# A change to a kernel

A Trainium2 kernel in raw Bass. Each change is traced through the code before it is run; then its result is given, and at the end why.

## The inputs

From the reference program:

~~~python
kernel_name = 'mk_seq_postln_d2_jaxref_r4_7f6b8a'
~~~

The reference program's inputs, by name, type and shape:

~~~text
L0_attn_x: float32 [2, 1024, 512]
L0_attn_wq: float32 [512, 512]
L0_attn_wk: float32 [512, 512]
L0_attn_wv: float32 [512, 512]
L0_attn_wo: float32 [512, 512]
L0_attn_lambda_q1: float32 [16]
L0_attn_lambda_k1: float32 [16]
L0_attn_lambda_q2: float32 [16]
L0_attn_lambda_k2: float32 [16]
L0_attn_subln_w: float32 [32]
L0_ffn_gate_w: int32 [2048, 512]
L0_ffn_gate_scale: float32 [2048]
L0_ffn_up_w: int32 [2048, 512]
L0_ffn_up_scale: float32 [2048]
L0_ffn_down_w: int32 [512, 2048]
L0_ffn_down_scale: float32 [512]
L1_attn_Wq: float32 [512, 512]
L1_attn_Wk: float32 [128, 512]
L1_attn_Wv: float32 [128, 512]
L1_attn_Wo: float32 [512, 512]
L1_attn_lambda_q1: float32 [16]
L1_attn_lambda_k1: float32 [16]
L1_attn_lambda_q2: float32 [16]
L1_attn_lambda_k2: float32 [16]
L1_attn_ln_w: float32 [32]
L1_ffn_weight: float32 [512, 512]
L1_ffn_scale_weight: float32 [512]
L1_ffn_bias: float32 [512]
~~~

## The kernel

This version passes the check below. Parts that the changes do not touch are left out, as marked.

~~~python
import math
from contextlib import ExitStack
import concourse.bass as bass
from concourse import mybir
F32 = mybir.dt.float32
BF16 = mybir.dt.bfloat16
I32 = mybir.dt.int32
F32R = mybir.dt.float32r
ALU = mybir.AluOpType
ACT = mybir.ActivationFunctionType
AX = mybir.AxisListType
ds = bass.ds
P = 128
B, T, D = 2, 1024, 512
TOK = B * T
KD = D // P
CH = 512
NCH = TOK // CH
NT = TOK // P
HD = 16
VD = 2 * HD
# ... lines 22 to 25 left out
FT = FFN // P
# ... lines 27 to 32 left out
KT = T // P
QC = T // CH
QPC = CH // P
HEADS = B * NH
SBUF_ALIGN = 32
GT = 2
GROUPS = FT // GT
# ... lines 40 to 47 left out
PRING = 4
RING = 4
SCORE_BANKS = 3
# ... lines 51 to 56 left out
class Layer:
    def __init__(self, name, k_dims, v_dims, causal, pattern, first_pairs, copied_after):
# ... lines 59 to 64 left out
        self.tile = [(c, m) for c in range(NCH) for m in (early if c else tiles)]
        self.steps = [(qc, kt, max(0, kt - QPC * qc) * P if causal else 0)
                      for qc in range(QC) for kt in range(QPC * (qc + 1) if causal else KT)]
        self.pairs = []
        for qt in range(KT):
            keys = (qt + 1) * P if causal else T
            for kc in range(-(-keys // CH)):
                self.pairs.append((qt, kc, min(CH, keys - kc * CH), causal and kc == qt // QPC))
        self.masking = [u for u, x in enumerate(self.pairs) if x[3]]
        self.qc_last = [max(s for s, x in enumerate(self.steps) if x[0] == qc) for qc in range(QC)]
# ... lines 75 to 78 left out
        self.filled_at, self.bank_at = {}, {}
        bank = fills = 0
        for item in self.items:
            if item[0] == "pair":
                self.bank_at["maxima", *item[1:], 0], self.bank_at["maxima", *item[1:], 1] = bank, bank + 1
                fills += 1
                self.filled_at["maxima", *item[1:], 0] = self.filled_at["maxima", *item[1:], 1] = fills
                bank += 2
            elif item[0] in ("maxima", "shift", "turn"):
                fills += 1
                self.bank_at[item], self.filled_at[item] = bank, fills
                bank += 1
    def projections(self):
        MT = self.q_tiles + self.k_tiles
        work = []
        for c in range(NCH):
# ... lines 95 to 97 left out
        out, at, shift_at = [], 0, None
# ... lines 99 to 109 left out
    def heads(self):
        S, U = len(self.steps), len(self.pairs)
        done = {"score": [SUM_LAG] * 2, "maxima": [self.first_pairs] * 2, "sum": 0, "shift": 1}
# ... lines 113 to 118 left out
        for _ in range(HEADS):
            for what in self.pattern:
# ... lines 121 to 129 left out
                elif what == "T" and turns:
                    out.append(("turn", *turns.pop(0)))
                elif what == "W":
                    n, s = divmod(done["sum"], S)
                    out.append(("sum", n, s))
                    done["sum"] += 1
                    if s in self.qc_last:
                        turns.append((n, self.qc_last.index(s)))
        return out + [("turn", *t) for t in turns]
    def masked_before(self, n, u):
        at = self.masking.index(u)
        return (n, self.masking[at - 1]) if at else (n - 1, self.masking[-1])
    def v_column(self, n):
        tile = (n // NH) * KT
        col = (n % NH) * VD if self.v_dims == D else ((n % NH) // (NH // KV_HEADS)) * VD
# ... lines 145 to 154 stand in the diff
        self.offset = -(-nc.sbuf_base // SBUF_ALIGN) * SBUF_ALIGN
        self.whole = ctx.enter_context(nc.sbuf_tensor(name, [P, size], F32))
    def taken_by(self, user, shape, dtype, at=0):
        return self.nc.alloc_sbuf_tensor_at(f"{self.name}_{user}", shape, dtype, offset=self.offset + 4 * at)
class Split:
    def __init__(self, hi, lo):
        self.hi, self.lo = hi, lo
    def __getitem__(self, at):
        return Split(self.hi[at], self.lo[at])
def product(pe, out, terms, start=True, stop=True):
    passes = [x for lhs, rhs in terms for x in ((lhs.hi, rhs.hi), (lhs.hi, rhs.lo), (lhs.lo, rhs.hi))]
    for i, (lhs, rhs) in enumerate(passes):
        last = pe.matmul(out, lhs, rhs, start=start and i == 0, stop=stop and i == len(passes) - 1)
    return last
def wait_from_first(engine, semaphore, count):
    if not isinstance(count, int) or count > 0:
        engine.wait_ge(semaphore, count)
def attention_phase(nc, L, xT, q_parts_d, k_parts_d, v_sb, attn_area, w_first, neg_lambda, C, early_q, early_k, loads, w_d=None,
                    x_stage=None, xT_d=None):
    S, U, KH, MT = len(L.steps), len(L.pairs), L.k_heads, L.q_tiles + L.k_tiles
    PAIRS = HEADS // 2
    widths = [D, L.k_dims, L.v_dims]
    first_load = xT_d is not None
    attn = attn_area.whole
    with ExitStack() as ctx:
        sb = lambda n, s, d: ctx.enter_context(nc.sbuf_tensor(f"{L.name}_{n}", s, d))
        ps = lambda n, s, d: ctx.enter_context(nc.psum_tensor(f"{L.name}_{n}", s, d))
        sem = lambda n: ctx.enter_context(nc.semaphore(f"{L.name}_{n}"))
        w_at = [KD * sum(widths[:i]) for i in range(3)]
        staged = [attn_area.whole[:, w_first + at:w_first + at + KD * x].rearrange("p (k n) -> p k n", k=KD)
                  for at, x in zip(w_at, widths)]
        w_area = Area(ctx, nc, f"{L.name}_w_hi", max(KD * sum(widths), PRING * 2 * CH + CH + 2 * QPC * VD))
        w = [Split(w_area.taken_by(f"w{n}", [P, KD, x], F32R, at),
                   attn_area.taken_by(f"{L.name}_w{n}_lo", [P, KD, x], F32R, w_first + at))
             for n, at, x in zip("qkv", w_at, widths)]
        part = [[sb(f"part{r}{i}", [P, CH], F32R) for i in range(PARTS)] for r in range(PART_BUFFERS)]
        q = [early_q] + [xT.hi[:, 2 * (i % 2):2 * (i % 2) + 2, (i // 2) * T:(i // 2 + 1) * T] for i in range(PAIR_RING)]
        k = [early_k] + [xT.lo[:, 2 * (i % 2):2 * (i % 2) + KH, (i // 2) * T:(i // 2 + 1) * T] for i in range(PAIR_RING)]
        prob = [w_area.taken_by(f"prob{i}", [P, 2, CH], F32, i * 2 * CH) for i in range(PRING)]
        sums = w_area.taken_by("sums", [P, CH], F32, PRING * 2 * CH)
        half = w_area.taken_by("half", [P, QPC, 2, VD], F32, PRING * 2 * CH + CH)
        ones_rows = attn_area.taken_by(f"{L.name}_ones_rows", [2, T], F32R, NT * D - T)
        ones = sb("ones", [P, VD], F32)
        maxima = sb("maxima", [P, 2, 2 * KT, 2], F32)
        shift = sb("shift", [P, 2 * KT], F32)
        shift_rows = [sb(f"shift_rows{i}", [2 * KT, P], F32R) for i in range(2)]
        if L.causal:
            masked_scores = [sb(f"masked_scores{i}", [P, CH], BF16) for i in range(2)]
            mask, mask_made = sb("mask", [P, CH], F32), sem("mask_made")
        recip = sb("recip", [P, QPC, 2, 1], F32)
        p_work = ps("p_work", [P, WORK_BANKS, CH], F32)
        p_score, p_out = p_work[:, 0:SCORE_BANKS, :], p_work[:, SCORE_BANKS, :]
        p_ring = ps("p_ring", [P, RING, CH], F32)
        w_in = x_in = 3 * [None]
        if first_load:
            w_in, x_in = [None, sem("w_in1"), sem("w_in2")], [None] + [sem(f"x_in{c}") for c in range(1, NCH)]
# ... lines 211 to 218 left out
        scored, exped, masked, summed, out_copied = (sem("scored"), sem("exped"), sem("masked"), sem("summed"),
                                                     sem("out_copied"))
        filled, freed = sem("filled"), sem("freed")
# ... lines 222 to 224 left out
        block = ctx.enter_context(nc.Block())
        jobs = [(staged[0][:, i, :], w[0][:, i, :], None) for i in range(KD)]
        if first_load:
            jobs += [(x_stage[:, i, 0:CH], xT[:, i, 0:CH], None) for i in range(KD)]
# ... lines 229 to 236 left out
        def diagonal(s):
            qc, kt, _ = L.steps[s]
            return L.causal and kt >= QPC * qc
        def selected(n, s):
            return n * sum(diagonal(i) for i in range(S)) + sum(diagonal(i) for i in range(s + 1))
        @block.sync
        def _(sp):
            def load(p):
# ... lines 245 to 250 left out
                else:
                    wait_stored(QC * MT)
                    sp.wait_ge(v_done, NT // B * ((i - 1) // 2 + 1))
                for sub in range(2):
                    for at in range(len(Q_PART)):
                        rows = slice(HALF * sub + at * HD, HALF * sub + (at + 1) * HD)
                        kept = slice(Q_PART[at] * HD, (Q_PART[at] + 1) * HD)
# ... lines 258 to 260 left out
                        kept = slice(K_PART[at] * HD, (K_PART[at] + 1) * HD)
                        heads = slice(first, first + 3, 2) if KH == 2 else slice(p, p + 1)
# ... lines 263 to 277 left out
            def load_x(c):
                cols = slice(c * CH, (c + 1) * CH)
# ... lines 280 to 319 left out
        def _(pool):
            pool.memset(ones_rows[:, :].bitcast(F32), 1.0).then_inc(ready, 1)
            if L.causal:
                pool.memset(mask[:, :], 0.0).then_inc(mask_made, 1)
                pool.wait_ge(mask_made, 1)
                pool.affine_select(out=mask[:, CH - P:CH], in_=mask[:, CH - P:CH], compare_op=ALU.is_ge, fill=MASKED,
                                   base=0, pattern=[[-1, P]], channel_multiplier=1).then_inc(mask_made, 1)
            if first_load:
                for c in range(1, NCH):
                    pool.wait_ge(x_in[c], 16)
                    for i in range(KD):
                        at = (slice(None), i, slice(c * CH, (c + 1) * CH))
                        pool.tensor_copy(xT.hi[at], x_stage[at]).then_inc(pool_hi, 1)
                        pool.wait_ge(pool_hi, (c - 1) * KD + i + 1)
                        pool.tensor_tensor(xT.lo[at], x_stage[at], xT.hi[at], ALU.subtract).then_inc(pool_lo, 1)
            for n in range(HEADS):
                for s in range(S):
                    if diagonal(s):
                        off = L.steps[s][2]
                        part = prob[(n * S + s) % PRING][:, :, off:off + P]
# ... lines 340 to 348 left out
        def _(pe):
# ... lines 350 to 352 left out
            def pair(n, u, subs=(0, 1)):
# ... lines 354 to 357 left out
                for sub in subs:
                    take_bank(("maxima", n, u, max(subs)))
                    rows = slice(HALF * sub, HALF * sub + SROWS)
                    filling = pe.matmul(p_ring[:, L.bank_at["maxima", n, u, sub] % RING, 0:keys],
                                        q[i][rows, n % 2, qt * P:(qt + 1) * P],
                                        k[i][rows, L.k_head(n), kc * CH:kc * CH + keys], start=True, stop=True)
                filling.then_inc(filled, 1)
            def turn_shift(n):
                pe.wait_ge(shift_made, n + 1)
                take_bank(("shift", n))
                pe.matmul(p_ring[0:2 * KT, L.bank_at["shift", n] % RING, 0:P], shift[:, :], C.ident[:, :], start=True,
                          stop=True).then_inc(filled, 1)
            def score(n, s, sub):
                qc, kt, off = L.steps[s]
# ... lines 372 to 378 left out
                rows = slice(HALF * sub, HALF * sub + FROWS)
                pe.matmul(p_score[:, at % SCORE_BANKS, off:CH], k[i][rows, L.k_head(n), kt * P:(kt + 1) * P],
                          q[i][rows, n % 2, qc * CH + off:(qc + 1) * CH], start=True, stop=True).then_inc(scored, 1)
            def sum_up(n, s):
                qc, kt, off = L.steps[s]
                step = n * S + s
                first, final = kt == 0, s == L.qc_last[qc]
                if step == 0:
                    pe.wait_ge(v_kept, NT)
                if first and n + qc:
                    pe.wait_ge(out_copied, QC * n + qc)
# ... lines 390 to 394 left out
                v = v_sb[:, (tile + kt) * L.v_dims + col:(tile + kt) * L.v_dims + col + VD]
                for sub in range(2):
                    for i, lhs in enumerate((v, ones[:, :])):
                        r0 = (2 * sub + i) * VD
                        summing = pe.matmul(p_out[r0:r0 + VD, off:CH], lhs, prob[step % PRING][:, sub, off:CH],
                                            start=first, stop=final)
                summing.then_inc(summed, 1)
            def turn(n, qc):
                pe.wait_ge(out_copied, QC * n + qc + 1)
                take_bank(("turn", n, qc))
                for i in range(QPC):
                    turning = pe.transpose(p_ring[:, L.bank_at["turn", n, qc] % RING, i * P:(i + 1) * P],
                                           sums[:, i * P:(i + 1) * P], C.ident[:, :])
                turning.then_inc(filled, 1)
            def wait_work_bank(*item):
                ahead = L.work_ahead[item]
                if ahead and ahead[0] == "unit":
                    pe.wait_ge(part_lo, ahead[1] + 1)
                elif ahead:
                    pe.wait_ge(v_kept, ahead[1] + 1)
            def unit(u):
                c, m = L.tile[u]
                if u == 0:
                    pe.wait_ge(split_lo, qk_jobs)
# ... lines 419 to 424 left out
                product(pe, p_work[:, L.work_at["unit", u], :],
                        [(lhs[:, i, mm * P:(mm + 1) * P], xT[:, i, c * CH:(c + 1) * CH]) for i in range(KD)]
                        ).then_inc(qk_done, 1)
            def values(t):
# ... lines 429 to 431 left out
                product(pe, p_work[:, L.work_at["values", t], 0:L.v_dims],
                        [(xT[:, i, t * P:(t + 1) * P], w[2][:, i, :]) for i in range(KD)]).then_inc(v_done, 1)
            pe.wait_ge(ready, 3)
            for what, *at in L.items:
# ... lines 436 to 444 left out
                    score(*at)
                elif what == "sum":
                    sum_up(*at)
                elif what == "turn":
                    turn(*at)
                else:
                    turn_shift(*at)
        @block.scalar
        def _(act):
            def copy_out(n, qc):
                act.wait_ge(summed, n * S + L.qc_last[qc] + 1)
                if n + qc:
                    before = ("turn", n, qc - 1) if qc else ("turn", n - 1, QC - 1)
                    act.wait_ge(filled, L.filled_at[before])
                act.activation(sums[:, :], p_out[:, :], ACT.Copy).then_inc(out_copied, 1)
            def exp(n, s, sub):
                qc, kt, off = L.steps[s]
                step = n * S + s
                at = 2 * step + sub
                act.wait_ge(scored, at + 1)
                if step >= PRING:
                    act.wait_ge(summed, step - PRING + 1)
                act.activation(prob[step % PRING][:, sub, off:CH], p_score[:, at % SCORE_BANKS, off:CH], ACT.Exp,
                               scale=HD ** -0.5).then_inc(exped, 1)
            for i, (src, to, came) in enumerate(jobs):
                if came:
                    act.wait_ge(came, 16)
                act.activation(to.hi, src, ACT.Copy).then_inc(split_hi, 1)
            for what, *at in L.items:
                if what == "unit":
# ... lines 475 to 478 left out
                    act.activation(part[u % PART_BUFFERS][0][:, :], p_work[:, L.work_at["unit", u], :], ACT.Copy
                                   ).then_inc(part_hi, 1)
                elif what == "values":
                    t = at[0]
                    act.wait_ge(v_done, t + 1)
                    act.activation(v_sb[:, t * L.v_dims:(t + 1) * L.v_dims], p_work[:, L.work_at["values", t], 0:L.v_dims], ACT.Copy
                                   ).then_inc(v_kept, 1)
            copies = {}
            for n in range(HEADS):
                for qc, s in enumerate(L.qc_last):
                    at = 2 * (n * S + s) + 1 + L.copied_after[qc]
                    copies.setdefault(min(at, 2 * HEADS * S - 1), []).append((n, qc))
# ... lines 491 to 495 left out
        def _(dve):
            def reduce(n, u, subs=(0, 1)):
# ... lines 498 to 500 left out
                for sub in subs:
                    dve.wait_ge(filled, L.filled_at["maxima", n, u, sub])
                    to = maxima[:, n % 2, sub * KT + qt, kc:kc + 1]
                    scores = p_ring[:, L.bank_at["maxima", n, u, sub] % RING, 0:keys]
                    if masking:
                        if (n, u, sub) == (0, L.masking[0], 0):
                            dve.wait_ge(mask_made, 2)
                        before = (n, u) > (0, L.masking[0]) and L.masked_before(n, u)
                        if before:
                            dve.wait_ge(freed, L.bank_at["maxima", before[0], before[1], sub] + 1)
                        dve.tensor_tensor_reduce(masked_scores[sub][:, 0:keys], scores, mask[:, CH - keys:CH], 1.0, MASKED,
                                                 ALU.add, ALU.max, to).then_inc(freed, 1)
                    else:
                        dve.tensor_reduce(to, scores, AX.X, ALU.max).then_inc(freed, 1)
            def make_shift(n):
                dve.wait_ge(freed, max(L.bank_at["maxima", n, U - 1, sub] for sub in range(2)) + 1)
                if n:
                    dve.wait_ge(filled, L.filled_at["shift", n - 1])
                dve.tensor_reduce(shift[:, :], maxima[:, n % 2, :, :], AX.X, ALU.max, negate=True).then_inc(shift_made, 1)
            def copy_shift(n):
                turned = p_ring[0:2 * KT, L.bank_at["shift", n] % RING, 0:P]
                dve.wait_ge(filled, L.filled_at["shift", n])
                if n:
                    dve.wait_ge(shift_in, 64 * n)
                dve.tensor_copy(shift_rows[0][:, :], turned).then_inc(shift_copied, 1)
                dve.wait_ge(shift_copied, 2 * n + 1)
                dve.tensor_tensor(shift_rows[1][:, :], turned, shift_rows[0][:, :], ALU.subtract
# ... lines 528 to 530 left out
            def keep(n, qc):
                kept, bank = QC * n + qc, L.bank_at["turn", n, qc]
                dve.wait_ge(filled, L.filled_at["turn", n, qc])
# ... lines 534 to 536 left out
                dve.reciprocal(recip[:, :, :, 0], cols[:, :, :, VD]).then_inc(out_recip, 1)
                dve.wait_ge(out_recip, kept + 1)
                dve.tensor_tensor(half[:, :, :, :], cols[:, :, :, 0:VD], recip[:, :, :, :].to_broadcast([P, QPC, 2, VD]),
                                  ALU.mult).then_inc(freed, 1)
                dve.wait_ge(freed, bank + 1)
                tiles = attn[:, :].rearrange("p (t c) -> p t c", c=D)
                tile = (n // NH) * KT + qc * QPC
                to = tiles[:, tile:tile + QPC, (n % NH) * VD:(n % NH + 1) * VD]
                dve.scalar_tensor_tensor(
                    out=to, in0=half[:, :, 1, :], scalar=neg_lambda, in1=half[:, :, 0, :],
                    op0=ALU.mult, op1=ALU.add).then_inc(out_kept, 1)
# ... lines 548 to 550 left out
            for i, (src, to, _) in enumerate(jobs):
                dve.wait_ge(split_hi, i + 1)
                dve.tensor_tensor(to.lo, src, to.hi, ALU.subtract).then_inc(split_lo, 1)
            for what, *at in L.items:
                if what == "unit":
                    u = at[0]
                    dve.wait_ge(part_hi, u + 1)
                    dve.tensor_tensor(part[u % PART_BUFFERS][1][:, :], p_work[:, L.work_at["unit", u], :],
                                      part[u % PART_BUFFERS][0][:, :], ALU.subtract).then_inc(part_lo, 1)
# ... lines 560 to 572 left out
    def step(i, par, live=lambda t: True):
# ... lines 574 to 584 left out
def mix_phase(nc, name, attn, wo_area, norm_w, x, xT, C, loads, convert=None):
    with ExitStack() as ctx:
        sb = lambda n, s, d: ctx.enter_context(nc.sbuf_tensor(f"{name}_{n}", s, d))
        ps = lambda n, s, d: ctx.enter_context(nc.psum_tensor(f"{name}_{n}", s, d))
        sem = lambda n: ctx.enter_context(nc.semaphore(f"{name}_{n}"))
# ... lines 590 to 598 left out
        stats = sb("stats", [P, 6], F32)
        mv = sb("mv", [P, 2], F32)
# ... lines 601 to 604 left out
        p_yT = ps("p_yT", [P, 2, KD, P], F32)
# ... lines 606 to 608 left out
        turned, turned_hi, turned_lo, projected = sem("turned"), sem("turned_hi"), sem("turned_lo"), sem("projected")
        added, stat1, stat2, std_done, rstd_done, offset_done, y_done = (
            sem("added"), sem("stat1"), sem("stat2"), sem("std_done"), sem("rstd_done"), sem("offset_done"),
            sem("y_done"))
        y_turned, y_hi, y_lo = sem("y_turned"), sem("y_hi"), sem("y_lo")
# ... lines 614 to 623 left out
        def _(dve):
            def invert(t, par):
# ... lines 626 to 629 left out
                wait_from_first(dve, turned, t - 1)
                dve.tensor_tensor(normed[par][:, :].rearrange("p (h w) -> p h w", w=VD),
                                  attn[:, ds(t * D, D)].rearrange("p (h w) -> p h w", w=VD),
                                  inv_rms[:, :].unsqueeze(2).to_broadcast([P, NH, VD]), ALU.mult).then_inc(scaled, 1)
            def scalars(t, par):
                dve.wait_ge(std_done, t + 1)
                wait_from_first(dve, y_done, t)
                dve.reciprocal(rstd[:, :], std[:, :]).then_inc(rstd_done, 1)
                dve.wait_ge(rstd_done, t + 1)
                dve.scalar_tensor_tensor(out=offset[:, :], in0=mv[:, 0:1], scalar=-1.0, in1=rstd[:, :],
                                         op0=ALU.mult, op1=ALU.mult).then_inc(offset_done, 1)
            def rest_of_turned(t, par):
                dve.wait_ge(turned_hi, t + 1)
                wait_from_first(dve, projected, t - 1)
                dve.tensor_tensor(normed_T[par].lo[:, :, :], p_nT[:, par, :, :], normed_T[par].hi[:, :, :],
                                  ALU.subtract).then_inc(turned_lo, 1)
            def rest_of_y(t, par):
                dve.wait_ge(y_hi, t + 1)
                dve.tensor_tensor(xT.lo[:, :, ds(t * P, P)], p_yT[:, par, :, :], xT.hi[:, :, ds(t * P, P)],
                                  ALU.subtract).then_inc(y_lo, 1)
            def mean_squares(t, par):
                dve.wait_ge(squared, t + 1)
                wait_from_first(dve, rooted, t)
                dve.tensor_reduce(mean_sq[:, :], square[:, :].rearrange("p (h w) -> p h w", w=VD), AX.X,
                                  ALU.add).then_inc(summed, 1)
            def add(t, par):
                dve.wait_ge(projected, t + 1)
                dve.tensor_tensor(tile(t), p_o[:, par, :], tile(t), ALU.add).then_inc(added, 1)
                dve.wait_ge(added, t + 1)
                dve.memset(idle[:, :], 0.0)
                dve.bn_stats(stats[:, :], tile(t)).then_inc(stat1, 1)
                dve.wait_ge(stat1, t + 1)
                wait_from_first(dve, offset_done, t)
                dve.memset(idle[:, :], 0.0)
                dve.bn_aggr(mv[:, :], stats[:, :]).then_inc(stat2, 1)
# ... lines 665 to 667 left out
            for k in range(KD):
                dve.wait_ge(wo_hi, k + 1)
                dve.tensor_tensor(wo.lo[:, k, :], wo_stage[:, k, :], wo.hi[:, k, :], ALU.subtract).then_inc(wo_lo, 1)
# ... lines 671 to 673 left out
        def _(act):
# ... lines 675 to 679 left out
            def deviation(t, par):
                act.wait_ge(stat2, t + 1)
                wait_from_first(act, rstd_done, t)
                act.activation(std[:, :], mv[:, 1:2], ACT.Sqrt, bias=C.eps[:, 0:1]).then_inc(std_done, 1)
            def turned_value(t, par):
                act.wait_ge(turned, t + 1)
                wait_from_first(act, projected, t - 1)
                act.activation(normed_T[par].hi[:, :, :], p_nT[:, par, :, :], ACT.Copy).then_inc(turned_hi, 1)
            def squares(t, par):
                wait_from_first(act, summed, t)
                act.activation(square[:, :], attn[:, ds(t * D, D)], ACT.Square).then_inc(squared, 1)
            def normalise(t, par):
                act.wait_ge(offset_done, t + 1)
                act.activation(tile(t), tile(t), ACT.Identity, bias=offset[:, 0:1], scale=rstd[:, 0:1]
                               ).then_inc(y_done, 1)
            def y_value(t, par):
                act.wait_ge(y_turned, t + 1)
                act.activation(xT.hi[:, :, ds(t * P, P)], p_yT[:, par, :, :], ACT.Copy).then_inc(y_hi, 1)
            for k in range(KD):
                act.wait_ge(wo_scaled, k + 1)
                act.activation(wo.hi[:, k, :], wo_stage[:, k, :], ACT.Copy).then_inc(wo_hi, 1)
# ... lines 701 to 703 left out
        def _(pe):
            def turn(t, par):
                pe.wait_ge(scaled, t + 1)
                wait_from_first(pe, turned_lo, t - 1)
                for i in range(KD):
                    last = pe.transpose(p_nT[:, par, i, :], normed[par][:, i * P:(i + 1) * P], C.ident[:, :])
                last.then_inc(turned, 1)
            def project(t, par):
                pe.wait_ge(turned_lo, t + 1)
                wait_from_first(pe, added, t - 1)
                product(pe, p_o[:, par, :], [(normed_T[par][:, i, :], wo[:, i, :]) for i in range(KD)]
                        ).then_inc(projected, 1)
            def turn_y(t, par):
                pe.wait_ge(y_done, t + 1)
                wait_from_first(pe, y_lo, t - 1)
                for i in range(KD):
                    last = pe.transpose(p_yT[:, par, i, :], x[:, t, i * P:(i + 1) * P], C.ident[:, :])
                last.then_inc(y_turned, 1)
            pe.wait_ge(wo_lo, KD)
            tile_pipeline(pe, (3, project), (5, turn_y), (1, turn), written_out=NT)
def convert_weights(pool, area, done=None):
    for i in range(3):
        piece = area.whole[:, i * GW:(i + 1) * GW]
        converted = pool.tensor_scalar(piece, piece.bitcast(I32), 1.0, -ZERO_POINT, ALU.mult, ALU.add)
        if done is not None:
            converted.then_inc(done, 1)
def ffn_group_loads(stage, weights, g):
    gate, up, down = weights
    cut = lambda i, **sizes: stage[:, i * GW:(i + 1) * GW].rearrange("p (k n) -> p k n", **sizes)
    return [(cut(0, k=KD), gate[:, :, ds(g * (GT * P), GT * P)]), (cut(1, k=KD), up[:, :, ds(g * (GT * P), GT * P)]),
            (cut(2, k=GT), down[:, ds(g * GT, GT), :])]
def ffn_phase(nc, weights, areas, d_scale, room, scales, x, xT, C, loads):
    name = "ffn"
    with ExitStack() as ctx:
        sb = lambda n, s, d: ctx.enter_context(nc.sbuf_tensor(f"{name}_{n}", s, d))
        ps = lambda n, s, d: ctx.enter_context(nc.psum_tensor(f"{name}_{n}", s, d))
        sem = lambda n: ctx.enter_context(nc.semaphore(f"{name}_{n}"))
        w = [Split(sb(f"w{i}_hi", [P, 3 * GW], F32R), area.taken_by("lo", [P, 3 * GW], F32R))
# ... lines 742 to 744 left out
        cut = lambda i, part, **sizes: Split(*(a[:, part * GW:(part + 1) * GW].rearrange("p (k n) -> p k n", **sizes)
                                               for a in (w[i].hi, w[i].lo)))
        wg, wu, wd = ([cut(i, part, k=k) for i in range(2)] for part, k in ((0, KD), (1, KD), (2, GT)))
        h_shape = [P, GROUP_BUFFERS, GT, CH]
        h = Split(room.taken_by("h_hi", h_shape, F32R), room.taken_by("h_lo", h_shape, F32R, H_SIZE))
        h_full = [sb(f"h{i}", [P, CH], F32) for i in range(2)]
        silu = [sb(f"silu{i}", [P, CH], F32) for i in range(2)]
        stats = sb("stats", [P, QPC, 6], F32)
        mv = sb("mv", [P, QPC, 2], F32)
        std, rstd, offset = sb("std", [P, QPC], F32), sb("rstd", [P, QPC], F32), sb("offset", [P, QPC], F32)
        group_scales = [sb(f"group_scales{i}", [P, 2, GT], F32) for i in range(2)]
        p_g = ps("p_g", [P, 2, CH], F32)
        p_u = ps("p_u", [P, 2, CH], F32)
        p_d = ps("p_d", [P, QPC, D], F32)
        p_yT = p_d[:, 2:4, :].rearrange("p b (k n) -> p b k n", k=KD)
# ... lines 760 to 763 left out
        d_done, added, stat1, stat2 = sem("d_done"), sem("added"), sem("stat1"), sem("stat2")
        std_done, rstd_done, offset_done, y_done = sem("std_done"), sem("rstd_done"), sem("offset_done"), sem("y_done")
        y_turned, y_hi, y_lo = sem("y_turned"), sem("y_hi"), sem("y_lo")
        block = ctx.enter_context(nc.Block())
        PREPARED = [[], [0], [1, 2], []]
        def over_groups(engine, group):
            group(0, 0)
            with engine.Fori(0, (GROUPS - 2) // 2, 1) as j:
                for i in range(2):
                    group(2 * j + 1 + i, 1 - i)
            group(GROUPS - 1, 1)
        @block.sync
        def _(sp):
            def load(g, par):
                wait_from_first(sp, d_done, (g - 1) * (NCH * QPC))
# ... lines 779 to 783 left out
            with sp.Fori(0, GROUPS // 2 - 1, 1) as j:
# ... lines 785 to 787 left out
            sp.wait_ge(w_in, 16 * 3 * (GROUPS - 1))
        @block.gpsimd
        def _(pool):
            for g in range(1, GROUPS):
# ... lines 792 to 794 left out
        def _(pe):
            def gate_up(n, c, par):
                for i in range(GT):
                    m = n * GT + i
                    at = slice(c * CH, (c + 1) * CH)
                    wait_from_first(pe, silu_done, m - 1)
                    product(pe, p_g[:, i % 2, :], [(wg[par][:, k, i * P:(i + 1) * P], xT[:, k, at]) for k in range(KD)]
                            ).then_inc(g_done, 1)
# ... lines 803 to 823 stand in the diff
                    n = g * NCH + c
# ... lines 825 to 837 stand in the diff
                n = g * NCH + c
                for i in range(GT):
                    m = n * GT + i
                    act.wait_ge(g_done, m + 1)
                    if c == 0 and i == 0:
                        act.wait_ge(scales_ready, g + 1)
                    wait_from_first(act, h_done, m - 1)
                    act.activation(silu[i % 2][:, :], p_g[:, i % 2, :], ACT.Silu, scale=group_scales[par][:, 0, i:i + 1]
# ... lines 846 to 848 left out
                    act.activation(h.hi[:, c % 2, i, :], h_full[i % 2][:, :], ACT.Copy).then_inc(h_hi, 1)
            def prepare(g, par, i):
                if not isinstance(g, int) or g:
# ... lines 852 to 854 left out
                piece = slice(i * GW, (i + 1) * GW)
                act.activation(w[par].hi[:, piece], real[par][:, piece], ACT.Copy).then_inc(w_hi, 1)
            def deviation(c):
                act.wait_ge(stat2, (c + 1) * QPC)
                wait_from_first(act, rstd_done, c)
                act.activation(std[:, :], mv[:, :, 1], ACT.Sqrt, bias=C.eps[:, 0:1]).then_inc(std_done, 1)
                act.wait_ge(offset_done, c + 1)
                for t in range(QPC):
                    tile = x[:, c * QPC + t, :]
                    act.activation(tile, tile, ACT.Identity, bias=offset[:, t:t + 1], scale=rstd[:, t:t + 1]
                                   ).then_inc(y_done, 1)
            def y_value(c):
                for t in range(QPC):
                    u = c * QPC + t
                    act.wait_ge(y_turned, u + 1)
                    act.activation(xT.hi[:, :, u * P:(u + 1) * P], p_yT[:, t % 2, :, :], ACT.Copy).then_inc(y_hi, 1)
            def group(g, par):
# ... lines 872 to 881 stand in the diff
                            prepare(g + 1, 1 - par, i)
# ... lines 883 to 890 stand in the diff
            def gate_up(g, c, par):
                n = g * NCH + c
                for i in range(GT):
                    m = n * GT + i
                    dve.wait_ge(u_done, m + 1)
                    dve.wait_ge(silu_done, m + 1)
                    wait_from_first(dve, h_lo, m - 1)
                    if c == 0 and i == 0:
                        dve.wait_ge(scales_ready, g + 1)
                    dve.scalar_tensor_tensor(out=h_full[i % 2][:, :], in0=p_u[:, i % 2, :],
                                             scalar=group_scales[par][:, 1, i:i + 1], in1=silu[i % 2][:, :],
                                             op0=ALU.mult,
                                             op1=ALU.mult).then_inc(h_done, 1)
# ... lines 904 to 924 stand in the diff
                    dve.reciprocal(rstd[:, :], std[:, :]).then_inc(rstd_done, 1)
# ... lines 926 to 938 stand in the diff
                    wait_from_first(dve, h_done, (g - 1) * (NCH * GT))
                    dve.tensor_copy(group_scales[par][:, :, :], scales[:, :, ds(g * GT, GT)]).then_inc(scales_ready, 1)
                if i == 2:
                    wait_from_first(dve, w_real, 3 * g)
                    for k in range(GT):
                        cols = slice(2 * GW + k * D, 2 * GW + (k + 1) * D)
                        dve.tensor_tensor(real[par][:, cols], real[par][:, cols], d_scale[:, :], ALU.mult
                                          ).then_inc(w_scaled, 1)
                piece = slice(i * GW, (i + 1) * GW)
                dve.wait_ge(w_hi, 3 * g + i + 1)
                dve.tensor_tensor(w[par].lo[:, piece], real[par][:, piece], w[par].hi[:, piece], ALU.subtract
                                  ).then_inc(w_lo, 1)
            def group(g, par):
                last = isinstance(g, int) and g > 0
                for c in range(NCH):
# ... lines 954 to 971 stand in the diff
    with ExitStack() as ctx:
        sb = lambda n, s, d: ctx.enter_context(nc.sbuf_tensor(f"{name}_{n}", s, d))
        ps = lambda n, s, d: ctx.enter_context(nc.psum_tensor(f"{name}_{n}", s, d))
        sem = lambda n: ctx.enter_context(nc.semaphore(f"{name}_{n}"))
        w_stage = w_area.whole[:, :].rearrange("p (k n) -> p k n", k=KD)
        w = Split(sb("w_hi", [P, KD, D], F32R), w_area.taken_by("lin_w_lo", [P, KD, D], F32R))
        stats = sb("stats", [P, 6], F32)
        mv = sb("mv", [P, 2], F32)
        idle = sb("idle", [P, 1], F32)
        std, rstd, offset = sb("std", [P, 1], F32), sb("rstd", [P, 1], F32), sb("offset", [P, 1], F32)
        p_o = ps("p_o", [P, 2, D], F32)
        w_scaled, w_hi, w_lo = sem("w_scaled"), sem("w_hi"), sem("w_lo")
        o_done, biased, added, stat1, stat2, std_done, rstd_done, offset_done, y_done = (
            sem("o_done"), sem("biased"), sem("added"), sem("stat1"), sem("stat2"), sem("std_done"),
            sem("rstd_done"), sem("offset_done"), sem("y_done"))
        stored = sem("stored")
        block = ctx.enter_context(nc.Block())
        tile = lambda t: x[:, ds(t, 1), :].squeeze(1)
        @block.sync
        def _(sp):
            for t in range(NT):
                sp.wait_ge(y_done, t + 1)
# ... lines 994 to 996 left out
        def _(pool):
            with pool.Fori(0, NT, 1) as t:
                pool.tensor_tensor(tile(t), tile(t), bias, ALU.add).then_inc(biased, 1)
        @block.tensor
        def _(pe):
            def project(t, par):
                wait_from_first(pe, added, t - 1)
                product(pe, p_o[:, par, :], [(xT[:, i, t * P:(t + 1) * P], w[:, i, :]) for i in range(KD)]
# ... lines 1005 to 1008 left out
        def _(act):
            def deviation(t, par):
                act.wait_ge(stat2, t + 1)
                wait_from_first(act, rstd_done, t)
                act.activation(std[:, :], mv[:, 1:2], ACT.Sqrt, bias=C.eps[:, 0:1]).then_inc(std_done, 1)
            def normalise(t, par):
                act.wait_ge(offset_done, t + 1)
                act.activation(tile(t), tile(t), ACT.Identity, bias=offset[:, 0:1], scale=rstd[:, 0:1]
                               ).then_inc(y_done, 1)
            for k in range(KD):
                act.wait_ge(w_scaled, k + 1)
                act.activation(w.hi[:, k, :], w_stage[:, k, :], ACT.Copy).then_inc(w_hi, 1)
            tile_pipeline(act, (1, deviation), (1, normalise))
        @block.vector
        def _(dve):
            def add(t, par):
                dve.wait_ge(o_done, t + 1)
                dve.wait_ge(biased, t + 1)
                dve.tensor_tensor(tile(t), p_o[:, par, :], tile(t), ALU.add).then_inc(added, 1)
                dve.wait_ge(added, t + 1)
                dve.memset(idle[:, :], 0.0)
                dve.bn_stats(stats[:, :], tile(t)).then_inc(stat1, 1)
                dve.wait_ge(stat1, t + 1)
                wait_from_first(dve, offset_done, t)
                dve.memset(idle[:, :], 0.0)
                dve.bn_aggr(mv[:, :], stats[:, :]).then_inc(stat2, 1)
            def scalars(t, par):
                dve.wait_ge(std_done, t + 1)
                wait_from_first(dve, y_done, t)
                dve.reciprocal(rstd[:, :], std[:, :]).then_inc(rstd_done, 1)
                dve.wait_ge(rstd_done, t + 1)
                dve.scalar_tensor_tensor(out=offset[:, :], in0=mv[:, 0:1], scalar=-1.0, in1=rstd[:, :],
                                         op0=ALU.mult, op1=ALU.mult).then_inc(offset_done, 1)
            for k in range(KD):
                dve.tensor_tensor(w_stage[:, k, :], w_stage[:, k, :], scale, ALU.mult).then_inc(w_scaled, 1)
            for k in range(KD):
                dve.wait_ge(w_hi, k + 1)
                dve.tensor_tensor(w.lo[:, k, :], w_stage[:, k, :], w.hi[:, k, :], ALU.subtract).then_inc(w_lo, 1)
            tile_pipeline(dve, (1, scalars), (0, add))
class Constants:
    pass
def setup_phase(nc, C, lambdas, neg_lambda, norm_ws, norm_w, loads):
    with ExitStack() as ctx:
        sb = lambda n, s, d: ctx.enter_context(nc.sbuf_tensor(f"set_{n}", s, d))
        sem = lambda n: ctx.enter_context(nc.semaphore(f"set_{n}"))
# ... lines 1054 to 1061 left out
        def _(sp):
            for dst, src in loads:
                sp.dma_start(dst, src).then_inc(rest_in, 16)
            for l in range(2):
# ... lines 1066 to 1069 left out
                for i in range(P // VD):
                    sp.dma_start(norm_w[i * VD:(i + 1) * VD, l:l + 1], norm_ws[l].unsqueeze(1)).then_inc(rest_in, 16)
            sp.wait_ge(rest_in, 16 * (len(loads) + 2 * (P // VD)))
        @block.gpsimd
        def _(pool):
            pool.memset(C.ident[:, :], 0.0).then_inc(blank, 1)
            pool.memset(C.eps[:, :], EPS).then_inc(blank, 1)
# ... lines 1077 to 1080 left out
        def _(dve):
# ... lines 1082 to 1084 left out
            dve.tensor_reduce(dots[:, :, :], prod[:, :, :, :], AX.X, ALU.add).then_inc(products, 1)
# ... lines 1086 to 1093 left out
def program(nc, A, out):
# ... lines 1095 to 1099 left out
    with ExitStack() as ctx:
        sb = lambda n, s, d: ctx.enter_context(nc.sbuf_tensor(n, s, d))
        C = Constants()
        C.ident = sb("ident", [P, P], F32)
        C.eps = sb("eps", [P, 1], F32)
# ... lines 1105 to 1111 left out
        xT = Split(*(room.taken_by("all", [P, KD, TOK], F32R) for room in xT_rooms))
# ... lines 1113 to 1185 left out
~~~

## The check

Each version is built for the chip and then run in the instruction-level simulator with its race detector on. The run must end, and the outputs must be finite and agree with the reference within bounds. A version can fail by a data race, a semaphore race, a deadlock, NaN or inf, wrong values, a read of memory that it has not written, or a refusal by the build. The simulator fills memory that was never written with NaN and refuses most reads of bytes that still belong to an earlier tile.

## Change 1, to the kernel above

~~~diff
--- before.py
+++ after.py
@@ -145,10 +145,10 @@
         return tile, col
     def k_head(self, n):
         return n % 2 if self.k_heads == 2 else 0
-L0 = Layer("l0", D, D, False, "SQRWTURSQRWWVUQVQRWWQRQUVURWQRVUQVWURQVURWXVURQWWQVQRSWUVURQRWVUQVPWWUVQRURWWTV",
-           24, (5, 3))
-L1 = Layer("l1", D // 4, D // 4, True, "QQRSWRSQRUVQWRSUQRWWTSQVWXTRSUPWWRPSQVWWRQUVPSQURWWWV",
-           20, (5, 3))
+L0 = Layer("l0", D, D, False, "VUQWWPRSUWRQVQVVWRQRUUQWUUURRQWQURSQWWXURUVRQWUVRQVQWWRVRQSWWQVSPTTRVSWWWVQR",
+           24, (4, 3))
+L1 = Layer("l1", D // 4, D // 4, True, "PVRWSQVTQRVUVRWWWUUQRVQWRURWXQRUQUVWRUQVWUVURQRQWTQVRVUWWWQUV",
+           20, (3, 2))
 class Area:
     def __init__(self, ctx, nc, name, size):
         self.nc, self.name = nc, name
@@ -803,21 +803,21 @@
                     wait_from_first(pe, h_done, m - 1)
                     product(pe, p_u[:, i % 2, :], [(wu[par][:, k, i * P:(i + 1) * P], xT[:, k, at]) for k in range(KD)]
                             ).then_inc(u_done, 1)
-            def down(n, c, par, banks):
+            def down(n, c, par, banks, turned=None):
                 pe.wait_ge(h_lo, GT * n + GT)
                 for t in range(QPC):
+                    if turned is not None:
+                        turn(turned * QPC + t)
                     wait_from_first(pe, added, n * QPC + t + 1 - banks)
                     product(pe, p_d[:, t % banks, :],
                             [(h[:, c % 2, i, t * P:(t + 1) * P], wd[par][:, i, :]) for i in range(GT)]
                             ).then_inc(d_done, 1)
-            def turn(c):
-                for t in range(QPC):
-                    u = c * QPC + t
-                    pe.wait_ge(y_done, u + 1)
-                    wait_from_first(pe, y_lo, u - 1)
-                    for i in range(KD):
-                        last = pe.transpose(p_yT[:, t % 2, i, :], x[:, u, i * P:(i + 1) * P], C.ident[:, :])
-                    last.then_inc(y_turned, 1)
+            def turn(u):
+                pe.wait_ge(y_done, u + 1)
+                wait_from_first(pe, y_lo, u - 1)
+                for i in range(KD):
+                    last = pe.transpose(p_yT[:, u % 2, i, :], x[:, u, i * P:(i + 1) * P], C.ident[:, :])
+                last.then_inc(y_turned, 1)
             def group(g, par):
                 pe.wait_ge(w_lo, 3 * g + 3)
                 for c in range(NCH):
@@ -825,13 +825,12 @@
                     gate_up(n, c, par)
                     if not (isinstance(g, int) and n == 0):
                         banks = 2 if isinstance(g, int) and g and c else QPC
-                        down(n - 1, (c - 1) % NCH, par if c else 1 - par, banks)
-                    if isinstance(g, int) and g and c >= 2:
-                        turn(c - 2)
+                        turned = c - 2 if isinstance(g, int) and g and c >= 2 else None
+                        down(n - 1, (c - 1) % NCH, par if c else 1 - par, banks, turned)
             over_groups(pe, group)
-            down(GROUPS * NCH - 1, NCH - 1, 1, 2)
-            turn(NCH - 2)
-            turn(NCH - 1)
+            down(GROUPS * NCH - 1, NCH - 1, 1, 2, NCH - 2)
+            for t in range(QPC):
+                turn((NCH - 1) * QPC + t)
         @block.scalar
         def _(act):
             def gate_up(g, c, par):
@@ -872,10 +871,10 @@
                 for c in range(NCH):
                     gate_up(g, c, par)
                     if isinstance(g, int) and g:
+                        if c >= 2:
+                            y_value(c - 2)
                         if c >= 1:
                             deviation(c - 1)
-                        if c >= 2:
-                            y_value(c - 2)
                     else:
                         for i in PREPARED[c]:
                             wait_from_first(act, d_done, g * NCH * QPC)
@@ -883,8 +882,8 @@
             for i in range(3):
                 prepare(0, 0, i)
             over_groups(act, group)
+            y_value(NCH - 2)
             deviation(NCH - 1)
-            y_value(NCH - 2)
             y_value(NCH - 1)
         @block.vector
         def _(dve):
@@ -904,21 +903,33 @@
                     dve.wait_ge(h_hi, m + 1)
                     dve.tensor_tensor(h.lo[:, c % 2, i, :], h_full[i % 2][:, :], h.hi[:, c % 2, i, :], ALU.subtract
                                       ).then_inc(h_lo, 1)
-            def add(n, c, final=False):
+            def rest_of_y(u):
+                at = slice(u * P, (u + 1) * P)
+                dve.wait_ge(y_hi, u + 1)
+                dve.tensor_tensor(xT.lo[:, :, at], p_yT[:, u % 2, :, :], xT.hi[:, :, at], ALU.subtract
+                                  ).then_inc(y_lo, 1)
+            def measure(n, c, t):
+                u = c * QPC + t
+                dve.wait_ge(added, n * QPC + t + 1)
+                if c:
+                    dve.wait_ge(offset_done, c)
+                dve.bn_stats(stats[:, t, :], x[:, u, :]).then_inc(stat1, 1)
+                dve.wait_ge(stat1, u + 1)
+                dve.bn_aggr(mv[:, t, :], stats[:, t, :]).then_inc(stat2, 1)
+            def add(n, c, final=False, turned=None):
                 banks = 2 if final else QPC
                 for t in range(QPC):
+                    if turned is not None:
+                        rest_of_y(turned * QPC + t)
                     tile = x[:, c * QPC + t, :]
                     dve.wait_ge(d_done, n * QPC + t + 1)
                     wait_from_first(dve, added, n * QPC + t - 1)
                     dve.tensor_tensor(tile, p_d[:, t % banks, :], tile, ALU.add).then_inc(added, 1)
-                    if final:
-                        u = c * QPC + t
-                        dve.wait_ge(added, n * QPC + t + 1)
-                        if c:
-                            dve.wait_ge(offset_done, c)
-                        dve.bn_stats(stats[:, t, :], tile).then_inc(stat1, 1)
-                        dve.wait_ge(stat1, u + 1)
-                        dve.bn_aggr(mv[:, t, :], stats[:, t, :]).then_inc(stat2, 1)
+                    if final and c == NCH - 1:
+                        measure(n, c, t)
+                if final and c < NCH - 1:
+                    for t in range(QPC):
+                        measure(n, c, t)
                 if final:
                     dve.wait_ge(std_done, c + 1)
                     wait_from_first(dve, y_done, c * QPC)
@@ -926,13 +937,6 @@
                     dve.wait_ge(rstd_done, c + 1)
                     dve.scalar_tensor_tensor(out=offset[:, :], in0=mv[:, :, 0], scalar=-1.0, in1=rstd[:, :],
                                              op0=ALU.mult, op1=ALU.mult).then_inc(offset_done, 1)
-            def rest_of_y(c):
-                for t in range(QPC):
-                    u = c * QPC + t
-                    at = slice(u * P, (u + 1) * P)
-                    dve.wait_ge(y_hi, u + 1)
-                    dve.tensor_tensor(xT.lo[:, :, at], p_yT[:, t % 2, :, :], xT.hi[:, :, at], ALU.subtract
-                                      ).then_inc(y_lo, 1)
             def prepare(g, par, i):
                 if i == 0:
                     wait_from_first(dve, silu_done, (g - 1) * (NCH * GT))
@@ -954,18 +958,16 @@
                     n = g * NCH + c
                     gate_up(g, c, par)
                     if not (isinstance(g, int) and n == 0):
-                        add(n - 1, (c - 1) % NCH, last and c > 0)
-                    if last and c >= 2:
-                        rest_of_y(c - 2)
+                        add(n - 1, (c - 1) % NCH, last and c > 0, c - 2 if last and c >= 2 else None)
                     if not last:
                         for i in PREPARED[c]:
                             prepare(g + 1, 1 - par, i)
             for i in range(3):
                 prepare(0, 0, i)
             over_groups(dve, group)
-            add(GROUPS * NCH - 1, NCH - 1, True)
-            rest_of_y(NCH - 2)
-            rest_of_y(NCH - 1)
+            add(GROUPS * NCH - 1, NCH - 1, True, NCH - 2)
+            for t in range(QPC):
+                rest_of_y((NCH - 1) * QPC + t)
 def linear_phase(nc, w_area, scale, bias, x, xT, out_d, C):
     name = "lin"
     BANKS = 4
~~~

### Trace

1. The diff, in order.
- `L0`'s pattern string is new and `copied_after` goes from (5, 3) to (4, 3). This alters the PE item order in `L.items`, `bank_at`, `filled_at`, and the waits on `filled`, `freed`, `summed` and `out_copied`.
- `L1`'s pattern is new, with `copied_after` (3, 2).
- FFN PE: `turn` now takes one tile, and `down` calls it before each product. This touches `p_yT` (banks 2 and 3 of `p_d`), `y_done`, `y_lo` and `y_turned`.
- FFN ACT: `y_value(c - 2)` now comes before `deviation(c - 1)`, in the loop and in the tail.
- FFN DVE: `rest_of_y(u)` runs per tile inside `add`. `measure` is split out and, except for the last chunk, runs after all four adds.
- The three tails are adapted to match.

2. Sizes for L0: T = 1024, P = 128 and CH = 512, so KT = 8 and QC = 2. Not causal, so S = 16 steps, of which 0..7 belong to qc 0 and 8..15 to qc 1. `qc_last` is [7, 15]. U is 16.

3. Do the letters of the new L0 pattern still add up? W occurs 16 times, one sum per step. Q and R occur 14 times each with P twice, giving 16 per sub. U and V occur 11 times each with S five times, again 16 per sub. T occurs twice and X once. The totals hold. The decoding of Q, R, U, V, S, P and X is left out, so the order inside those streams is not judged.

4. T and W are printed. W emits `out.append(("sum", n, s))` and then, `if s in self.qc_last`, appends a turn. T does `out.append(("turn", *turns.pop(0)))`, and only `turns` being non-empty allows it. `done["sum"]` starts at 0, so within each head the eighth W is s = 7 and the ninth is s = 8.

5. Position of the Ws in the new L0 string, cut after each group: `VUQWW` (2), `PRSUW` (3), `RQVQVVW` (4), `RQRUUQW` (5), `UUURRQW` (6), `QURSQWW` (8), `XURUVRQW` (9), `UVRQVQWW` (11), `RVRQSWW` (13), `QVSPTT`, `RVSWWW` (16), `VQR`. Both Ts therefore stand after W13 and before W14.

6. Trip for head 0. W8 queues turn (0, 0). W9 is sum (0, 8): `first` holds and n + qc = 1, so PE runs `pe.wait_ge(out_copied, QC * n + qc)`, which is 1. `copy_out(0, 0)` has n + qc = 0 and so waits only on `summed`, which sum (0, 7) supplies. That passes. After W13 the first T pops (0, 0) and the second finds the list empty and emits nothing. W16 queues (0, 1), which leaves head 0 still pending.

7. Trip for head 1. W1 is sum (1, 0), which waits for out_copied ≥ 2. `copy_out(0, 1)` needs `filled` to reach turn (0, 0), already earlier on PE, so this passes. W8 is sum (1, 7) and queues (1, 0) behind (0, 1). No T has occurred yet in this head.

8. W9 of head 1 is sum (1, 8): kt = 0 and qc = 1, so PE waits for out_copied ≥ 2·1 + 1 = 3. The third increment is `copy_out(1, 0)` on ACT. There n + qc = 1 and qc = 0, so `before = ("turn", n - 1, QC - 1)` is turn (0, 1), and ACT runs `act.wait_ge(filled, L.filled_at[before])`.

9. Where is turn (0, 1) emitted? Only by the first T of head 1, after W13, and so four sums later than W9 on the same PE queue. Could other increments lift `filled` to that count? `filled_at` numbers fills in the order of `L.items`, and PE walks that list with `for what, *at in L.items`. Before W9 every fill issued has a smaller number, and the turn itself contributes the needed one. The wait cannot be met early.

10. Could `copied_after` move things out of the way? It only places `copy_out(1, 0)` within ACT's exp stream. The wait inside it does not depend on that place, and `out_copied` counts copies, of which (1, 0) is the third. The cycle stands: PE at sum (1, 8) waits for ACT's copy, ACT waits for a PE turn behind that sum.

11. The same test on the earlier L0 string as a control on the reading. Its first T is after W1 and pops (n − 1, 1), ahead of W9. Its second T is after W16 and pops (n, 0), ahead of the next head's W1. Both waits are met there, so the reading of T and W agrees with a passing kernel.

12. L1 in the new form: S = 12, `qc_last` = [3, 11], and the first W of qc 1 is W5. The T's stand after W1 and after W9. The first pops (n − 1, 1) before W5 and the second pops (n, 0) before the next head begins. No cycle of this kind.

13. FFN, PSUM. `turn(u)` writes bank 2 + u % 2 after `wait_from_first(pe, y_lo, u - 1)`, so `rest_of_y(u - 2)`, and `y_value`'s activation for tile u - 2 before it, have finished reading. In the last group the products with c ≥ 1 use `banks` = 2, that is banks 0 and 1. The first turn waits on `y_done`, which follows the adds that last read banks 2 and 3. The accesses stay in order.

14. FFN, progress. At c = 2 PE runs turn 0, product 0, turn 1, product 1, then turn 2, which needs y_lo ≥ 1. DVE reaches `rest_of_y(0)` first and ACT has `y_value(0)` ahead of `deviation(1)`, so it arrives. Product 2 needs the first add, which follows `rest_of_y(0)`. In the tail, turns 8..11 pair with chunk 3 the same way, and `deviation(3)` comes after `y_value(2)`, whose turns need only `y_done` from chunk 2. This closes.

15. FFN, statistics. `measure` waits for its own `added` count and for `offset_done` ≥ c before overwriting `stats` and `mv`, and `stat1` orders each aggregate behind its statistics. `normalise` follows `offset_done`, after all four measures. No unordered access appears.

16. Weighing. The FFN changes hold. The new L0 pattern puts the turn of the previous head's second half behind the sum that depends on it, with every wait in the cycle printed. It is met in head 1 on every schedule and before the FFN is reached. The forecast is a deadlock.

Verdict before the run: it deadlocks (chance of passing: 4 in 100).

### Result

The version deadlocked.

~~~text
DeadlockException: Deadlock detected!
simulate(): machine quiescent with 15 timeline(s) still parked — deadlock:
  Core 0: PE waits for ACT, ACT waits for PE.
  The program has branches, so an instruction said to be still to come may never run.
  Core 0: PE is stuck at I-1765 (EventSemaphore, just before kernel.py:399): l0_out_copied (Sem133) is 2 and must be >= 3. ACT I-8908 (Activation, kern
~~~

## Trying a fix

Steps 8 and 9 found this fault: in L0, `l0_out_copied` is 2 and PE needs 3 before sum (1, 8), while ACT's third copy waits for turn (0, 1) behind that sum. The message is cut in ACT's part. The first T must precede W9.

~~~diff
--- before.py
+++ after.py
@@ -146,5 +146,5 @@
     def k_head(self, n):
         return n % 2 if self.k_heads == 2 else 0
-L0 = Layer("l0", D, D, False, "VUQWWPRSUWRQVQVVWRQRUUQWUUURRQWQURSQWWXURUVRQWUVRQVQWWRVRQSWWQVSPTTRVSWWWVQR",
+L0 = Layer("l0", D, D, False, "VUQWTWPRSUWRQVQVVWRQRUUQWUUURRQWQURSQWWXURUVRQWUVRQVQWWRVRQSWWQVSPTRVSWWWVQR",
            24, (4, 3))
 L1 = Layer("l1", D // 4, D // 4, True, "PVRWSQVTQRVUVRWWWUUQRVQWRURWXQRUQUVWRUQVWUVURQRQWTQVRVUWWWQUV",
~~~

The first T now follows W1 and pops (n - 1, 1) before W9; its `out_copied` threshold equals W1's. The second, still after W13, pops (n, 0) before the next head, also in head 0, where the first finds nothing. Letter counts are unchanged. The new turn order shifts ring banks, but `bank_at` and `filled_at` follow it. L1 and the FFN never ran in the failing version, so a hidden second fault is the main risk. Chance of passing: 85 in 100.

The patched version passed the check.

The run confirms the moved T for L0 and the L1 and FFN edits in the simulator; the patched version was not run on a chip. The patch cures the cycle and gives up the first T's place after W13. No other string needed mending. "The first T must precede W9" is too strong: with one `sums` buffer, turn (0, 1) has to precede sum (1, 8); a second buffer would also break the cycle.

## Why change 1 failed

An in-order queue must issue the item that frees a shared buffer before the item that waits for its next fill. Here the buffer is `sums`, and the rule is in the code. The earlier L0 string kept it with its first T after W1. A chip would hang as well (not run): the Trainium skill's page on hangs lists an unsatisfiable set of semaphore waits as a cause.

The trace in hindsight. The forecast was right, by the real cause. Steps 6 to 9 decided it. Letter counts and W positions recount correctly.

Step 14 is false in "whose turns need only `y_done` from chunk 2": `turn` also runs `wait_from_first(pe, y_lo, u - 1)`, 7 to 10 for tiles 8 to 11, and the turns stand among products that wait on `added`. Step 15 names `normalise`, which `ffn_phase` does not define: there that activation stands inside `deviation`. The order that the step states, behind `offset_done`, is true.

Step 3 left the unseen decoding open. The patched version keeps the order of all letters but one T, and the FFN edits whole, so its result settles those doubts for the simulator.

To carry over. When an interleaving pattern for in-order queues is reordered, follow each shared buffer's release through the next head: where both stand in one queue, the item that frees it must be issued before the first item that waits for the fill which needs that release.
